# Filler matmuls in the PSUM accumulator bank between the projection jobs and the first attention units, with the accumulator clear moved after them

A Trainium2 kernel in raw Bass, reviewed for correctness before it was run.

## The reference

~~~python
import numpy as np
import jax
import jax.numpy as jnp
def _softmax(x, axis=-1):
    return jax.nn.softmax(x, axis=axis)
def _gelu(x):
    return jax.nn.gelu(x, approximate=True)
def _silu(x):
    return jax.nn.silu(x)
def _sigmoid(x):
    return jax.nn.sigmoid(x)
def _layernorm(x, axis=-1, eps=1e-05):
    m = jnp.mean(x, axis=axis, keepdims=True)
    v = jnp.var(x, axis=axis, keepdims=True)
    return (x - m) / jnp.sqrt(v + eps)
def _scatter_add(tgt, idx, src, axis=0):
    return tgt.at[idx].add(src)
def _segment_sum(src, seg, n):
    return jax.ops.segment_sum(src, seg, n)
kernel_name = 'mk_xattn_ffn_d1_seqx_r4_ca4cc9'
def setup_inputs(seed: int=0):
    np.random.seed(seed)
    _w = jnp.asarray
    def _rec_inputs():
        import jax
        import jax.numpy as jnp
        _rk = jax.random.key(seed)
        x = -0.0002928 + 1 * jax.random.normal(jax.random.fold_in(_rk, 1), (2, 512, 256), jnp.float32)
        _lenS = 512 - jax.random.randint(jax.random.fold_in(_rk, 7), (2,), 0, max(1, 512 // 4) + 1, jnp.int32)
        _lenS2 = 1024 - jax.random.randint(jax.random.fold_in(_rk, 8), (2,), 0, max(1, 1024 // 4) + 1, jnp.int32)
        _ctx_1024P = jax.random.normal(jax.random.fold_in(_rk, 11), (2, 16, 256), jnp.float32)
        _ctx_1024c = jax.random.dirichlet(jax.random.fold_in(_rk, 511), 0.3 * jnp.ones((16,), jnp.float32), (2, 1024))
        _ctx_1024t = jnp.einsum('bsk,bkd->bsd', _ctx_1024c, _ctx_1024P)
        _ctx_1024t = _ctx_1024t * jax.lax.rsqrt(jnp.mean(jnp.square(_ctx_1024t)) + 1e-12) * 0.953939
        ctx_1024 = -1.39393e-06 + 0.999914 * (_ctx_1024t + 0.3 * jax.random.normal(jax.random.fold_in(_rk, 611), (2, 1024, 256), jnp.float32))
        return (x, ctx_1024)
    x, ctx_1024 = _rec_inputs()
    def _L0_xattn_setup():
        import jax, jax.numpy as jnp
        import numpy as np
        D_EMB = 256
        N_HEAD = 16
        D_K = D_EMB // N_HEAD
        def _heads(x):
            B, S, _ = x.shape
            return x.reshape(B, S, N_HEAD, D_K).transpose(0, 2, 1, 3)
        key = jax.random.key(seed)
        ks = jax.random.split(key, 11)
        B, S = (2, 512)
        s = 1.0 / np.sqrt(D_EMB)
        inp = {'Q': jax.random.normal(ks[0], (B, S, D_EMB), jnp.float32), 'K': jax.random.normal(ks[1], (B, S, D_EMB), jnp.float32), 'V': jax.random.normal(ks[2], (B, S, D_EMB), jnp.float32), 'W_Q': jax.random.normal(ks[3], (D_EMB, D_EMB), jnp.float32) * s, 'b_Q': jax.random.normal(ks[4], (D_EMB,), jnp.float32) * s, 'W_K': jax.random.normal(ks[5], (D_EMB, D_EMB), jnp.float32) * s, 'b_K': jax.random.normal(ks[6], (D_EMB,), jnp.float32) * s, 'W_V': jax.random.normal(ks[7], (D_EMB, D_EMB), jnp.float32) * s, 'b_V': jax.random.normal(ks[8], (D_EMB,), jnp.float32) * s, 'W_O': jax.random.normal(ks[9], (D_EMB, D_EMB), jnp.float32) * s, 'b_O': jax.random.normal(ks[10], (D_EMB,), jnp.float32) * s}
        return inp
    _L0_xattn_all = _L0_xattn_setup()
    _L0_xattn_in = {k: v for k, v in _L0_xattn_all.items() if k in ('W_Q', 'b_Q', 'W_K', 'b_K', 'W_V', 'b_V', 'W_O', 'b_O')}
    del _L0_xattn_all
    def _L0_ffn_setup():
        import jax, jax.numpy as jnp
        import numpy as np
        D_MODEL = 256
        H_SHARED = 512
        H_ROUTED = 256
        N_EXPERTS = 8
        TOP_K = 2
        key = jax.random.key(seed)
        ks = jax.random.split(key, 8)
        B, T = (2, 512)
        sc_d = 1.0 / np.sqrt(D_MODEL)
        sc_hs = 1.0 / np.sqrt(H_SHARED)
        sc_hr = 1.0 / np.sqrt(H_ROUTED)
        return {'x': jax.random.normal(ks[0], (B, T, D_MODEL), dtype=jnp.float32), 'router_w': jax.random.normal(ks[1], (N_EXPERTS, D_MODEL), dtype=jnp.float32) * sc_d, 'router_bias': jnp.zeros((N_EXPERTS,), dtype=jnp.float32), 'sw1': jax.random.normal(ks[2], (D_MODEL, H_SHARED), dtype=jnp.float32) * sc_d, 'sw3': jax.random.normal(ks[3], (D_MODEL, H_SHARED), dtype=jnp.float32) * sc_d, 'sw2': jax.random.normal(ks[4], (H_SHARED, D_MODEL), dtype=jnp.float32) * sc_hs, 'ew1': jax.random.normal(ks[5], (N_EXPERTS, D_MODEL, H_ROUTED), dtype=jnp.float32) * sc_d, 'ew2': jax.random.normal(ks[6], (N_EXPERTS, H_ROUTED, D_MODEL), dtype=jnp.float32) * sc_hr}
    _L0_ffn_all = _L0_ffn_setup()
    _L0_ffn_in = {k: v for k, v in _L0_ffn_all.items() if k in ('router_w', 'router_bias', 'sw1', 'sw3', 'sw2', 'ew1', 'ew2')}
    del _L0_ffn_all
    return {'x': x, 'ctx_1024': ctx_1024, 'L0_xattn_W_Q': _L0_xattn_in['W_Q'], 'L0_xattn_b_Q': _L0_xattn_in['b_Q'], 'L0_xattn_W_K': _L0_xattn_in['W_K'], 'L0_xattn_b_K': _L0_xattn_in['b_K'], 'L0_xattn_W_V': _L0_xattn_in['W_V'], 'L0_xattn_b_V': _L0_xattn_in['b_V'], 'L0_xattn_W_O': _L0_xattn_in['W_O'], 'L0_xattn_b_O': _L0_xattn_in['b_O'], 'L0_ffn_router_w': _L0_ffn_in['router_w'], 'L0_ffn_router_bias': _L0_ffn_in['router_bias'], 'L0_ffn_sw1': _L0_ffn_in['sw1'], 'L0_ffn_sw3': _L0_ffn_in['sw3'], 'L0_ffn_sw2': _L0_ffn_in['sw2'], 'L0_ffn_ew1': _L0_ffn_in['ew1'], 'L0_ffn_ew2': _L0_ffn_in['ew2']}
def reference(x, ctx_1024, L0_xattn_W_Q, L0_xattn_b_Q, L0_xattn_W_K, L0_xattn_b_K, L0_xattn_W_V, L0_xattn_b_V, L0_xattn_W_O, L0_xattn_b_O, L0_ffn_router_w, L0_ffn_router_bias, L0_ffn_sw1, L0_ffn_sw3, L0_ffn_sw2, L0_ffn_ew1, L0_ffn_ew2):
    import jax
    import jax.numpy as jnp
    def _L0_xattn_ref(Q, K, V, W_Q, b_Q, W_K, b_K, W_V, b_V, W_O, b_O):
        import jax, jax.numpy as jnp
        import numpy as np
        D_EMB = 256
        N_HEAD = 16
        D_K = D_EMB // N_HEAD
        def _heads(x):
            B, S, _ = x.shape
            return x.reshape(B, S, N_HEAD, D_K).transpose(0, 2, 1, 3)
        q = _heads(Q @ W_Q.T + b_Q)
        k = _heads(K @ W_K.T + b_K)
        v = _heads(V @ W_V.T + b_V)
        scale = 1.0 / jnp.sqrt(jnp.asarray(D_K, q.dtype))
        scores = jnp.einsum('bhqd,bhkd->bhqk', q, k) * scale
        probs = jax.nn.softmax(scores, axis=-1)
        attn = jnp.einsum('bhqk,bhkd->bhqd', probs, v)
        B, H, S, d = attn.shape
        attn = attn.transpose(0, 2, 1, 3).reshape(B, S, H * d)
        return attn @ W_O.T + b_O
    def _L0_ffn_ref(x, router_w, router_bias, sw1, sw3, sw2, ew1, ew2):
        import jax, jax.numpy as jnp
        import numpy as np
        D_MODEL = 256
        H_SHARED = 512
        H_ROUTED = 256
        N_EXPERTS = 8
        TOP_K = 2
        B, T, C = x.shape
        xf = x.reshape(-1, C)
        shared_out = jax.nn.silu(xf @ sw1) * (xf @ sw3) @ sw2
        s = jax.nn.sigmoid((xf @ router_w.T).astype(jnp.float32))
        sel_scores = s + router_bias.astype(jnp.float32)
        _, topk_idx = jax.lax.top_k(sel_scores, TOP_K)
        s_sel = jnp.take_along_axis(s, topk_idx, axis=1)
        denom = s_sel.sum(axis=1, keepdims=True)
        gates = jnp.where(denom > 1e-09, s_sel / (denom + 1e-09), 1.0 / TOP_K).astype(x.dtype)
        one_hot = jax.nn.one_hot(topk_idx, N_EXPERTS, dtype=x.dtype)
        comb = jnp.einsum('nke,nk->ne', one_hot, gates)
        h = jax.nn.gelu(jnp.einsum('nd,edh->neh', xf, ew1), approximate=False)
        y = jnp.einsum('neh,ehd->ned', h, ew2)
        routed_out = jnp.einsum('ned,ne->nd', y, comb)
        return (shared_out + routed_out).reshape(B, T, C)
    x = x + _L0_xattn_ref(_layernorm(x, axis=-1), ctx_1024, ctx_1024, L0_xattn_W_Q, L0_xattn_b_Q, L0_xattn_W_K, L0_xattn_b_K, L0_xattn_W_V, L0_xattn_b_V, L0_xattn_W_O, L0_xattn_b_O)
    x = x + _L0_ffn_ref(_layernorm(x, axis=-1), L0_ffn_router_w, L0_ffn_router_bias, L0_ffn_sw1, L0_ffn_sw3, L0_ffn_sw2, L0_ffn_ew1, L0_ffn_ew2)
    return x
_drawn_inputs = setup_inputs
def setup_inputs(seed=0):
    import zlib
    import numpy as np
    out = dict(_drawn_inputs(seed))
    spreads = {'L0_ffn_router_bias': (0.0, 0.1)}
    factors = {}
    for name, (base, spread) in spreads.items():
        noise = np.random.default_rng([zlib.crc32(name.encode()), seed]).standard_normal(out[name].shape)
        drawn = base * np.exp(spread * noise) if base else spread * noise
        out[name] = jnp.asarray(drawn.astype(out[name].dtype))
    for name, factor in factors.items():
        out[name] = (out[name] * factor).astype(out[name].dtype)
    return out
~~~

## The kernel before

This version passed the check below.

Parts that the change does not touch are left out, as marked.

~~~python
from contextlib import ExitStack
import concourse.bass as bass
from concourse import mybir
F32 = mybir.dt.float32
F32R = mybir.dt.float32r
BF16 = mybir.dt.bfloat16
I32 = mybir.dt.int32
ALU = mybir.AluOpType
ACT = mybir.ActivationFunctionType
AX = mybir.AxisListType
P = 128
B, S, T, D = 2, 512, 1024, 256
NH, DK = 16, 16
NE, HS = 8, 512
HT = HS // P
N = 512
KT = D // P
GH = 4
NG = B * NH // GH
HG = NH // GH
QT = S // P
KP = T // P // 2
UG = GH * KP
NU = NG * UG
H_FIRST = 9
LEAD = 22
TERMS = 3
HP = P // 2
RSTEP = HP // DK
BIAS_ROW = TERMS
ZERO_ROW = BIAS_ROW + 2 * RSTEP
DVE_ENDS = 6
WARM = 16
EPS = 1e-5
PARTS_RING = 6
SLOTS = 3
PR = 8
EARLY = NE
NTL = EARLY + NE + 9
XW = D + 1
XV = 8
NQ = (NTL + 1) // 2
SHARED = EARLY // 2
YR = 6
EW = 8
EXPERT = 2048
LOADS = ((0, 2), (2, 4), (4, EARLY), (8, 10), (10, 12), (12, 18), (18, NTL))
def xattn_ffn(nc, x, ctxT, wqT, wkT, wvT, woP, smalls, bias_rows, sw1, sw3, sw2, ew1, ew2, out):
    splits = [("w", 0), ("c", 0, 0), ("c", 0, 1), ("w", 1), ("w", 2), ("c", 1, 0), ("c", 1, 1)]
    jobs = [("K", 0, 0, 0), ("T", 0, 0, 0), ("T", 0, 1, 0), ("K", 0, 0, 1), ("Q", 0, 0, 0)]
    jobs += [("K", 0, 1, 0), ("K", 0, 1, 1), ("Q", 0, 1, 0)]
    jobs += [("V", 0, i, 0) for i in range(4)] + [("T", 1, 0, 0), ("T", 1, 1, 0)]
    for m in range(2):
        jobs += [("K", 1, m, 0), ("K", 1, m, 1), ("Q", 1, m, 0)]
    jobs += [("V", 1, i, 0) for i in range(4)]
    NJ = len(jobs)
    kq_jobs = [j for j in jobs if j[0] in "KQ"]
    kq_of = {j: c for c, j in enumerate(kq_jobs)}
    def job_frees(i, upto):
        return sum(1 for n in range(upto) if n % 4 == i)
    def around_unit(n):
        todo = []
        if n >= 4:
            q = n // 4 - 1
            if q < NU // 4:
                todo += [("pv", q, n % 4 // 2, n % 2)]
        big, r = n // UG, n % UG
        if r == 11 and big + 1 < NG:
            todo += [("negmax", big + 1)]
        g = big - 1
        if 0 <= g < NG:
            if r == 3:
                todo += [("evac", g)]
            if r == (11 if g < DVE_ENDS else 6) and g < NG - 1:
                todo += [("recip", g)]
            if g == DVE_ENDS and r == 11:
                todo += [("sums", g)]
            if g == DVE_ENDS and r == 12:
                todo += [("norm", g)]
        g = big - 2
        if 0 <= g < DVE_ENDS:
            if r == 5:
                todo += [("sums", g)]
            if r == 9:
                todo += [("norm", g)]
        if n == (HG + 1) * UG + 13:
            todo += [("oproj_part", 0, i // 2, i % 2) for i in range(2 * HG - 2)] + [("oproj", 0)]
        i = n - (NG - 1) * UG - H_FIRST
        if 0 <= i < 8:
            todo += [("h_part", 0, i // KT, i % KT) if i < 4 else ("oproj_part", 1, i // 2 - 2, i % 2)]
        r = n - (NG - 2) * UG
        if 1 <= r <= 4:
            todo += [("stats2", 0, r - 1)]
        if r == 5:
            todo += [("var2", 0)]
        if r == 9:
            todo += [("norm2", 0)]
        if r == 12:
            todo += [("xpose2", 0)]
        if 14 <= r <= 17:
            todo += [("logits", 0, r - 14)]
        for at, kind in ((18, ("router", 0)), (20, ("choose", 0, 0)), (20, ("choose", 0, 1)), (22, ("rank", 0)),
                         (23, ("place", 0, 0)), (23, ("place", 0, 1)), (29, ("experts", 0)), (30, ("gates", 0))):
            if r == at:
                todo += [kind]
        return todo
    steps = [("stats", 0), ("rstd", 0), ("split", 0), ("split", 1), ("norm1", 0), ("split", 2), ("split", 3)]
    steps += [("job", 0), ("job", 1), ("job", 2), ("mid", 0), ("mid", 1), ("mid", 2), ("job", 3), ("mid", 3)]
    steps += [("job", 4), ("mid", 4), ("split", 4), ("job", 5), ("mid", 5), ("stats", 1), ("rstd", 1)]
    steps += [("job", 6), ("mid", 6), ("job", 7), ("mid", 7), ("norm1", 1), ("job", 8), ("job", 9)]
    steps += [("split", 5), ("split", 6), ("job", 10)]
    beside_max = {0: [11], 2: [12, 13], 4: [14], 6: [15], 8: [16], 10: [17], 12: [18], 13: [19],
                  15: [20], 17: [21], 19: [22], 21: [23]}
    for m in range(LEAD):
        steps.append(("max", m))
        steps += [("job", n) for n in beside_max.get(m, [])]
        if m == 3:
            steps += [("mid", 12), ("mid", 13)]
        if m == UG + 1:
            steps.append(("negmax", 0))
    steps.append(("clear",))
    for n in range(NU + 6):
        if n < NU:
            steps.append(("unit", n, n + LEAD if n + LEAD < NU else None))
        steps += around_unit(n)
    pairs = [(tb, k) for tb in range(2) for k in range(HT)]
    steps += [("oproj_part", 1, 2, 0), ("turn_sums",), ("recip", NG - 1), ("oproj_part", 1, 2, 1), ("sums", NG - 1)]
    steps += [("h", 0), ("norm", NG - 1), ("h_up", 0), ("h_lo", 0), ("h_part", 1, 0, 0), ("h_part", 1, 0, 1)]
    steps += [("h_part", 1, 1, 0), ("oproj", 1), ("h_part", 1, 1, 1), ("h", 1), ("h_part", 2, 0, 0), ("h_part", 2, 0, 1)]
    steps += [("stats2", 1, t) for t in range(4)] + [("var2", 1), ("h_part", 2, 1, 0), ("tx", 0), ("tx_lo", 0)]
    steps += [("h_part", 2, 1, 1), ("h", 2), ("h_up", 1), ("gelu_table",), ("th", 0), ("norm2", 1), ("tx", 1)]
    steps += [("tx_lo", 1), ("tt", 0), ("h_up", 2), ("xpose2", 1), ("th", 1), ("tt_lo", 0), ("tx", 2), ("h_lo", 1)]
    steps += [("exp_table",)] + [("logits", 1, t) for t in range(4)] + [("router", 1), ("silu_table",), ("ty", 0)]
    steps += [("tt", 1), ("h_part", 3, 0, 0), ("h_part", 3, 0, 1), ("h_part", 3, 1, 0), ("h_part", 3, 1, 1)]
    steps += [("choose", 1, 0), ("choose", 1, 1), ("tx_lo", 2), ("tt_lo", 1), ("rank", 1), ("h", 3), ("gelu_table",)]
    steps += [("th", 2), ("place", 1, 0), ("place", 1, 1), ("ty", 1), ("h_up", 3), ("tx", 3), ("tx_lo", 3), ("tt", 2)]
    steps += [("tt_lo", 2), ("silu_table",), ("h_mm", 4), ("h", 4), ("gelu_table",), ("h_lo", 2), ("h_lo", 3), ("th", 3)]
    steps += [("ty", 2), ("y", 0, 0), ("h_up", 4), ("y", 0, 1), ("experts", 1), ("tt", 3), ("add_y", 0, 0), ("tt_lo", 3)]
    steps += [("y", 0, 2), ("y", 0, 3), ("silu_table",), ("ty", 3), ("add_y", 0, 1), ("h_lo", 4), ("gates", 1)]
    steps += [("h_mm", 5), ("h", 5), ("h_up", 5), ("h_lo", 5), ("h_mm", 6), ("h", 6), ("tx", 4), ("gelu_table",), ("tx_lo", 4)]
    steps += [("h_up", 6), ("tx", 5), ("th", 4), ("tx_lo", 5), ("h_lo", 6)]
    for q in range(6, NQ + 3):
        for kind, r in (("tx", q), ("th", q - 1), ("tt", q - 2), ("ty", q - 3)):
            if SHARED <= r < NQ:
                steps.append((kind, r))
                if kind in ("tx", "tt"):
                    steps.append((kind + "_lo", r))
        if 0 <= q - NQ + 1 < 4:
            steps.append(("combine", 0, q - NQ + 1))
    steps.append(("silu_table",))
    steps += [("h_mm", 7), ("h", 7), ("h_up", 7), ("h_lo", 7)]
    steps += [("y_part", k) for k in range(HT)] + [("add_y", 1, 0), ("add_y", 1, 1)]
    steps += [("combine", 1, t) for t in range(4)]
    def tiles_of(q):
        return range(2 * q, min(2 * q + 2, NTL))
    def width(q):
        return D * len(tiles_of(q))
    ring_at = {}
    for st in steps:
        if st[0] == "unit" and st[2] is not None:
            ring_at[("max", st[2])] = len(ring_at)
        if st[0] in ("max", "xpose2", "rank") or st == ("negmax", 0) or st[0] == "h_mm":
            ring_at[("h", st[1]) if st[0] == "h_mm" else st] = len(ring_at)
        if st[0] == "oproj_part" and st[2:] == (0, 0):
            ring_at[("oproj", st[1])] = len(ring_at)
        if st[0] == "sums" and DVE_ENDS <= st[1] < NG - 1:
            ring_at[st] = len(ring_at)
        if st == ("y", 0, 0) or st == ("y_part", 0):
            ring_at[("y", 0 if st[0] == "y" else 1)] = len(ring_at)
        if st[0] == "logits" and st[2] == 0:
# ... lines 171 to 180 left out
    ALL_TILES = len(tile_at)
    def tiles_upto(n):
        return tile_at[("score", n, 1)] + 1
    NSW = 6
    NCH = NSW + 2 * NE
# ... lines 186 to 194 left out
    with ExitStack() as ctx:
        def sb(name, shape, dt):
            return ctx.enter_context(nc.sbuf_tensor(name, shape, dt))
        def sem(name):
            return ctx.enter_context(nc.semaphore(name))
        psum = ctx.enter_context(nc.psum_tensor("psum", [P, 8, N], F32))
        bank = [psum[:, i, :] for i in range(8)]
        acc = bank[3]
        x_sb = sb("x_sb", [P, 8, D], F32)
        EWT = sb("EWT", [P, 2 * NE, 1024], F32R)
        R1 = EWT[:, 0:8, :]
        SWH = sb("SWH", [P, NSW, 1024], F32R)
        WH = sb("WH", [P, 10, N], F32R)
        XT = sb("XT", [P, 8, N], F32R)
        PB = sb("PB", [P, PR, 2 * N], F32)
        VA = sb("VA", [P, B, 8, NH, DK + 1], F32)
        S2 = sb("S2", [P, 4, 1024], F32R)
        slots = [(t[:, i:i + 2, :], t[:, i + 2:i + 4, :]) for t, i in ((EWT, 12), (S2, 0), (EWT, 8))]
        QS = [q.rearrange("p a b -> p (a b)").rearrange("p (j t) -> p j t", j=GH) for q, _ in slots]
        KS = [k.rearrange("p a b -> p (a b)").rearrange("p (j t) -> p j t", j=GH) for _, k in slots]
        RAW = sb("RAW", [P, 2, N], F32)
        TMP = sb("TMP", [P, 3, N], F32)
        RU = sb("RU", [P, N], F32R)
# ... lines 218 to 224 left out
        ident = sb("ident", [P, P], F32)
        identb = sb("identb", [P, P], BF16)
        identr = sb("identr", [P, P], F32R)
        selr = sb("selr", [P, P], F32R)
# ... lines 229 to 256 left out
        WK, WQ, WV = 0, 1, 2
# ... lines 258 to 260 left out
        U = [TMP[:, 0, :], TMP[:, 1, :]]
        RC = TMP[:, 2, :]
# ... lines 263 to 270 left out
        xgv = va[0][:, 0:XV * XW].rearrange("p (n c) -> p n c", c=XW)
        xgp = late[:, 4 * XW:14 * XW].rearrange("p (n c) -> p n c", c=XW)
        def rows_of(lo, hi):
            return xgp[:, lo - XV:hi - XV] if XV <= lo < XV + 10 else xgv[:, lo % (XV + 10):(hi - 1) % (XV + 10) + 1]
        ys = [va[1][:, i * N:(i + 1) * N] for i in range(4)] + [TMP[:, i, :] for i in range(2)]
        hs = [RAW[:, i, :] for i in range(2)]
        xb = [[WH[:, 2 * i + u, :] for u in range(2)] for i in range(2)]
        hb = [[WH[:, 4 + 2 * i + u, :] for u in range(2)] for i in range(2)]
        yk = PB[:, 0:4, 0:N].rearrange("p t (k n) -> p t k n", k=2)
        work = [xnf[:, 4 * (1 - b) * XW:4 * (2 - b) * XW] for b in range(B)]
        lower = sb("lower", [P, P], BF16)
        ones = identb
        before = sb("before", [P, NE, NE], F32)
        steps128 = sb("steps128", [P, 4], F32)
        rows128 = sb("rows128", [P, NE + 1], F32)
        spare = sb("spare", [P, NTL], F32)
        ids = sb("ids", [P, 2 * B, 4], F32)
        column = sel
        kept = va[0][:, XV * XW:]
        gk = kept[:, 0:16].rearrange("p (b k t) -> p b k t", b=B, k=2)
        pos = kept[:, 16:32].bitcast(I32).rearrange("p (b i) -> p b i", b=B)
        texp = kept[:, 32:49].bitcast(I32)
        sidx = kept[:, 49:49 + NTL].bitcast(I32)
        left, left_row = kept[:, 74:82], kept[:, 82:90]
        both_b = kept[:, 92:108].bitcast(BF16).rearrange("p (t e) -> p t e", e=NE)
        rt = [w[:, 0:10 * 4 * NE].rearrange("p (i t e) -> p i t e", i=10, e=NE) for w in work]
        qs_d = [nc.dram_tensor(f"qs_d{m}", (B, 2, 2, DK, GH, N) if m == 0 else (B, 2, DK, 2, GH, N), F32,
                               kind="Internal").ap() for m in range(2)]
        xs_d = nc.dram_tensor("xs_d", (NTL * P, XW), F32, kind="Internal").ap()
        ys_d = nc.dram_tensor("ys_d", (NTL * P + 2 * B * S, D), F32, kind="Internal").ap()
        ks_d = [nc.dram_tensor(f"ks_d{m}", (B, 2, 2, 2, DK, GH, N) if m == 0 else (B, 2, 2, DK, 2, GH, N), F32,
                               kind="Internal").ap() for m in range(2)]
        ld_x = [sem(f"ld_x{b}") for b in range(B)]
        ld_ctx = [sem(f"ld_ctx{i}") for i in range(3)]
        ld_w = [sem(f"ld_w{w}") for w in range(3)]
        ld_wo = sem("ld_wo")
        ld_small = sem("ld_small")
        ld_rows = sem("ld_rows")
        consts = sem("consts")
        const_step = sem("const_step")
        one_row = sem("one_row")
        one_sum = sem("one_sum")
        ks_init = sem("ks_init")
        qs_init = sem("qs_init")
        acc_zero = sem("acc_zero")
        var_ready = sem("var_ready")
        rstd_guess = sem("rstd_guess")
        dve_chain = sem("dve_chain")
        xn_ready = sem("xn_ready")
        split_hi = sem("split_hi")
        w_lo = sem("w_lo")
        ctx_lo = [sem(f"ctx_lo{b}") for b in range(B)]
        pool_split = sem("pool_split")
        rw_split = sem("rw_split")
        pool_chain = sem("pool_chain")
        jobs_done = sem("jobs_done")
        job_free = [sem(f"job_free{i}") for i in range(4)]
        xt_hi = sem("xt_hi")
        kq_hi = sem("kq_hi")
        kq_full = sem("kq_full")
        kq_lo = sem("kq_lo")
        kq_stored = [sem(f"kq_stored{c}") for c in range(len(kq_jobs))]
        stk_loaded = [sem(f"stk_loaded{i}") for i in range(SLOTS)]
        bias_loaded = [sem(f"bias_loaded{i}") for i in range(2)]
        ring_full = sem("ring_full")
        ring_empty = [sem(f"ring_empty{i}") for i in range(2)]
        negm_ready = sem("negm_ready")
        scores_done = sem("scores_done")
        exp_done = sem("exp_done")
        pv_done = sem("pv_done")
        u_ready = sem("u_ready")
        a_hi = sem("a_hi")
        a_lo = sem("a_lo")
        bo_added = sem("bo_added")
        wraw_loaded = [sem(f"wraw_loaded{i}") for i in range(2)]
        w_split = sem("w_split")
        t2_hi = sem("t2_hi")
        rt_logits = sem("rt_logits")
        su_loaded = sem("su_loaded")
        su_recip = sem("su_recip")
        su_split = sem("su_split")
        consts_r = sem("consts_r")
        ru_loaded = sem("ru_loaded")
        ru_zero = sem("ru_zero")
        rc_scaled = sem("rc_scaled")
        rc_ready = sem("rc_ready")
        exp_zero = sem("exp_zero")
        rt_exp = sem("rt_exp")
        h_full = sem("h_full")
        h_free = sem("h_free")
        g_ready = sem("g_ready")
# ... lines 362 to 415 left out
        def _(sp):
# ... lines 417 to 426 left out
            def wait_parts(c):
                n = jobs.index(kq_jobs[c])
                sp.wait_ge(job_free[n % 4], n // 4 + 1)
                if c >= PARTS_RING:
                    sp.wait_ge(kq_lo, c - PARTS_RING + 1)
# ... lines 432 to 516 left out
            def sums_in(g):
# ... lines 518 to 521 left out
                for i in range(2):
                    sp.dma_start(raw(RU[DK + i::32, :]), raw(rsum_hl[:, i, :])).then_inc(ru_loaded, 16)
            def copy_x(b):
                sp.wait_ge(xn_ready, 12 + 4 * b)
# ... lines 526 to 582 left out
        def _(pool):
            pool.memset(exp_in[:, :], 0.0).then_inc(exp_zero, 1)
            pool.memset(mhalf[:, :], -0.5).then_inc(const_step, 1)
            for t in (ident, identb, sel):
                pool.memset(t[:, :], 0.0).then_inc(const_step, 1)
            pool.memset(one_rows[:, :], 0.0).then_inc(const_step, 1)
            pool.wait_ge(const_step, 5)
            for k in range(4):
                pool.affine_select(out=one_rows[:, k:k + 1], in_=one_rows[:, k:k + 1], compare_op=ALU.not_equal,
                                   fill=1.0, base=-(HP * (k // 2) + BIAS_ROW + RSTEP * (k % 2)), pattern=[[0, 1]],
                                   channel_multiplier=1).then_inc(one_row, 1)
            for t in (ident, identb):
                pool.affine_select(out=t[:, :], in_=t[:, :], compare_op=ALU.not_equal, fill=1.0, base=0,
                                   pattern=[[-1, P]], channel_multiplier=1).then_inc(consts, 1)
            sv = sel[:, :].rearrange("p (a i) -> p a i", a=4)
            pool.affine_select(out=sv, in_=sv, compare_op=ALU.not_equal, fill=1.0, base=-DK,
                               pattern=[[-32, 4], [0, 32]], channel_multiplier=1).then_inc(const_step, 1)
            pool.wait_ge(const_step, 6)
            pool.affine_select(out=sv, in_=sv, compare_op=ALU.not_equal, fill=1.0, base=-DK - 1,
                               pattern=[[-32, 4], [0, 32]], channel_multiplier=1).then_inc(consts, 1)
            pool.memset(raw(RU[:, :]), 0.0).then_inc(ru_zero, 1)
            pool.wait_ge(consts, 3)
            pool.tensor_scalar(identr[:, :], ident[:, :], 1.0, 1.0, ALU.mult, ALU.mult).then_inc(consts_r, 1)
# ... lines 606 to 612 left out
            for st in steps:
                if st[0] == "rstd":
                    guess_rstd(1 + st[1], slice(4 * st[1], 4 * st[1] + 4))
                elif st[0] == "job" and jobs[st[1]][0] in "KQ" and kq_of[jobs[st[1]]] >= PARTS_RING:
                    n, c = st[1], kq_of[jobs[st[1]]]
                    pool.wait_ge(kq_full, c - PARTS_RING + 1)
                    pool.wait_ge(job_free[n % 4], n // 4 + 1)
                    pool.tensor_tensor(parts[c % PARTS_RING][:, 1, :], kq_sum[c % 2],
                                       raw(parts[c % PARTS_RING][:, 0, :]), ALU.subtract).then_inc(kq_lo, 1)
# ... lines 622 to 655 left out
            def split_chunk(c):
# ... lines 657 to 659 left out
                else:
                    s = c - NSW
                    hi, lo = EWT[:, s, 0:N], EWT[:, s, N:]
                    if c == NSW:
                        pool.wait_ge(jobs_done, NJ)
                    if s == EW:
                        pool.wait_ge(scores_done, tiles_upto(UG * (NG - 2) - 1))
# ... lines 667 to 697 left out
            pool.tensor_copy(ids[:, :, :], ids_i).then_inc(order_consts, 1)
            pool.affine_select(out=lower[:, :], in_=lower[:, :], compare_op=ALU.is_gt, fill=0.0, base=0,
                               pattern=[[1, P]], channel_multiplier=-1).then_inc(order_consts, 1)
            pool.affine_select(out=before[:, :, :], in_=before[:, :, :], compare_op=ALU.is_gt, fill=0.0, base=0,
                               pattern=[[1, NE], [-1, NE]], channel_multiplier=0).then_inc(order_consts, 1)
            pool.wait_ge(order_consts, 13)
# ... lines 704 to 757 left out
        def _(act):
# ... lines 759 to 767 left out
            def job(n):
# ... lines 769 to 772 left out
                if kind == "V":
                    act.wait_ge(jobs_done, n + 1)
                    act.activation(VA[:, b, 2 * m:2 * m + 2, :, 0:DK],
                                   bank[n % 4].rearrange("p (t h d) -> p t h d", t=2, h=NH), ACT.Copy)\
                       .then_inc(job_free[n % 4], 1)
                if kind in "KQ":
                    c = kq_of[jobs[n]]
# ... lines 780 to 782 left out
                    if c >= PARTS_RING:
# ... lines 784 to 790 left out
                        act.activation(parts[c % PARTS_RING][:, 0, :], bank[n % 4][:, :], ACT.Identity,
                                       bias=kq_bias(kind, m)).then_inc(job_free[n % 4], 1)
                    else:
                        act.activation(parts[c][:, 0, :], bank[n % 4][:, :], ACT.Identity,
# ... lines 795 to 853 left out
            for st in steps:
# ... lines 855 to 860 left out
                elif st[0] == "evac" and st[1] < DVE_ENDS:
# ... lines 862 to 865 left out
                    elif g == 0:
                        act.wait_ge(acc_zero, 1)
                        act.wait_ge(kq_lo, len(kq_jobs) - PARTS_RING)
                    act.activation(U[g % 2], acc, ACT.Copy).then_inc(u_ready, 1)
                elif st[0] == "norm" and st[1] < DVE_ENDS:
                    g = st[1]
                    act.wait_ge(rc_ready, g + 1)
                    if g == 0:
                        act.wait_ge(jobs_done, NJ)
                    if g == HG:
                        act.wait_ge(ring_full, ring_at[("oproj", 0)] + 1)
# ... lines 877 to 913 left out
        def _(dve):
# ... lines 915 to 945 left out
            def job(n):
                kind, b, m, tb = jobs[n]
                if kind == "T":
                    i = 2 * b + m
                    dve.wait_ge(xt_hi, i + 1)
                    dve.tensor_tensor(xt_hl[1][:, m, b, :], bank[n % 4][:, :], raw(xt_hl[0][:, m, b, :]),
                                      ALU.subtract).then_inc(job_free[n % 4], 1)
                if kind in "KQ" and kq_of[jobs[n]] < PARTS_RING:
                    c = kq_of[jobs[n]]
                    dve.wait_ge(kq_hi, c + 1)
                    hi, lo = parts[c][:, 0, :], parts[c][:, 1, :]
                    dve.scalar_tensor_tensor(out=lo, in0=bank[n % 4][:, :], scalar=kq_bias(kind, m), in1=raw(hi),
                                             op0=ALU.add, op1=ALU.subtract).then_inc(job_free[n % 4], 1)
            bc = lambda v: v.broadcast_to([P, 4, NE])
            def per_token(b, i):
# ... lines 961 to 1135 left out
                   .then_inc(texp_ready, 1)
            def tiles_f(b):
                return work[b][:, 96:104]
            def combine(b, t):
                dve.wait_ge(yk_loaded[t], 16 * (b + 1))
                dst = x_sb[:, 4 * b + t, :]
                for k in range(2):
                    last = dve.scalar_tensor_tensor(out=dst, in0=yk[:, t, k], scalar=gk[:, b, k, t:t + 1], in1=dst,
                                                    op0=ALU.mult, op1=ALU.add)
                    if k == 0:
                        link(last)
                last.then_inc(combined, 1)
            def group(kind, q):
                w = width(q)
                if kind == "tx_lo":
                    dve.wait_ge(x_hi, q + 1)
                    i, last = tiles_of(q)[0], tiles_of(q)[-1] + 1
                    dve.tensor_tensor(sidx[:, i:last], rows_of(i, last)[:, :, D], spare[:, i:last], ALU.max)
                    hi, lo = xb[q % 2]
                    dve.tensor_tensor(lo[:, 0:w], bank[0][:, 0:w], raw(hi[:, 0:w]), ALU.subtract).then_inc(x_lo, 1)
                else:
                    dve.wait_ge(h_hi, q + 1)
                    hi, lo = hb[q % 2]
                    dve.tensor_tensor(lo[:, 0:w], bank[2][:, 0:w], raw(hi[:, 0:w]), ALU.subtract).then_inc(h_lo, 1)
            def ring_wait(st):
                dve.wait_ge(ring_full, ring_at[st] + 1)
            def maxima(m):
                g, r = m // UG, m % UG
                if r == 0 and g >= 2:
                    dve.wait_ge(negm_ready, g - 1)
                ring_wait(("max", m))
                k0 = 4 + 2 * (ring_at[("max", m)] % 2)
                dve.tensor_reduce(negm[:, g % 2, r // QT, r % QT:r % QT + 1],
                                  psum[:, k0:k0 + 2, :].rearrange("p a n -> p (a n)"), AX.X, ALU.max, negate=True)\
                   .then_inc(slot_empty(("max", m)), 1)
            def xt_low(i, b, src):
                dve.wait_ge(t2_hi, 2 * b + i + 1)
                return dve.tensor_tensor(xt_hl[1][:, i, b, :], src, raw(xt_hl[0][:, i, b, :]), ALU.subtract)
            dve.memset(raw(QS[0][:, :, :]), 0.0).then_inc(qs_init, 1)
            dve.wait_ge(one_row, 4)
            dve.tensor_reduce(one_col[:, :], one_rows[:, :], AX.X, ALU.add).then_inc(one_sum, 1)
            for st in steps:
                if st[0] == "mid":
                    job(st[1])
                elif st[0] == "clear":
                    dve.wait_ge(job_free[3], job_frees(3, NJ))
                    dve.memset(acc, 0.0).then_inc(acc_zero, 1)
                elif st[0] == "split" and splits[st[1]][:2] != ("c", 1):
                    split_low(st[1])
                elif st[0] == "stats":
                    dve.wait_ge(ld_x[st[1]], 16)
                    for t in range(4 * st[1], 4 * st[1] + 4):
                        last = dve.bn_stats(stats[:, t, :], x_sb[:, t, :])
                    link(last)
                    variances(st[1])
                elif st[0] == "norm1":
                    refine_rstd(1 + st[1], slice(4 * st[1], 4 * st[1] + 4))
                    for t in range(4 * st[1], 4 * st[1] + 4):
                        normalise(t)
                elif st[0] == "stats2":
                    b, t = st[1:]
                    dve.wait_ge(*freed(("oproj", b)))
                    link(dve.bn_stats(stats[:, 4 * b + t, :], x_sb[:, 4 * b + t, :]))
                elif st[0] == "var2":
                    variances(st[1])
                elif st[0] == "norm2":
                    b = st[1]
                    if b == 1:
                        dve.wait_ge(bias_loaded[(NG - 1) % 2], 64 * (NG // 2))
                    refine_rstd(3 + b, slice(4 * b, 4 * b + 4))
                    for t in range(4 * b, 4 * b + 4):
                        normalise(t)
                elif st[0] == "evac" and st[1] >= DVE_ENDS:
                    g = st[1]
                    dve.wait_ge(pv_done, 4 * (g + 1) * KP)
                    dve.wait_ge(rc_ready, g - 1)
                    dve.tensor_copy(U[g % 2], acc).then_inc(u_ready, 1)
                elif st[0] == "norm" and st[1] >= DVE_ENDS:
                    g = st[1]
                    dve.wait_ge(*(freed(("sums", g)) if g < NG - 1 else (sums_read, 1)))
                    bias = bv_sb[:, g % HG:g % HG + 1]
                    dve.tensor_scalar(ao[g % HG][0], RC, bias, None, ALU.add).then_inc(a_hi, 1)
                    dve.wait_ge(a_hi, g + 1)
                    dve.scalar_tensor_tensor(out=ao[g % HG][1], in0=RC, scalar=bias, in1=raw(ao[g % HG][0]),
                                             op0=ALU.add, op1=ALU.subtract).then_inc(a_lo, 1)
                elif st[0] == "xpose2":
                    b = st[1]
                    ring_wait(st)
                    xt_low(0, b, ring_bank(st, 0))
                    xt_low(1, b, ring_bank(st, 1)).then_inc(slot_empty(st), 1)
                elif st[0] == "router":
# ... lines 1227 to 1285 left out
        def _(pe):
            def product(dst, a_hl, b_hl, first=True, last=True):
                for i, (u, v) in enumerate(((0, 0), (0, 1), (1, 0))):
                    r = pe.matmul(dst, a_hl[u], b_hl[v], start=first and i == 0, stop=last and i == 2)
                return r
            def job(n):
                kind, b, m, tb = jobs[n]
                o = bank[n % 4]
                if n >= 4:
                    pe.wait_ge(job_free[n % 4], n // 4)
                if kind == "T":
                    pe.wait_ge(xn_ready, 4 * b + 4)
# ... lines 1298 to 1306 left out
                elif kind == "Q":
                    pe.wait_ge(w_lo, 2)
                    for kt in range(KT):
                        t = jobs.index(("T", b, kt, 0))
                        pe.wait_ge(job_free[t % 4], t // 4 + 1)
                    for kt in range(KT):
                        r = product(o[:, :], [w[:, kt, m * P:(m + 1) * P] for w in w_hl[WQ]],
# ... lines 1314 to 1331 left out
            def tile_wait(t):
                if t < 3:
                    pe.wait_ge(job_free[t], job_frees(t, NJ))
                else:
                    pe.wait_ge(exp_done, t - 2)
            def score(n, i):
# ... lines 1338 to 1342 left out
                pe.matmul(bank[t % 3], KS[s][rows, j, kp * P:(kp + 1) * P], QS[s][rows, j, :],
                          start=True, stop=True).then_inc(scores_done, 1)
            def maxima(m, half):
                g, r = m // UG, m % UG
                s, j, qt = g % SLOTS, r // QT, r % QT
                rows = slice(half * HP, (half + 1) * HP)
                return pe.matmul(ring_bank(("max", m), half), QS[s][rows, j, qt * P:(qt + 1) * P],
                                 KS[s][rows, j, :], start=True, stop=True)
            def stack_wait(g):
                pe.wait_ge(stk_loaded[g % SLOTS], stack_count(g))
# ... lines 1353 to 1420 left out
            for _ in range(WARM):
                pe.matmul(bank[3], identb[:, :], RU[:, :].bitcast(BF16)[:, 0:N], start=True, stop=True)
            for st in steps:
                if st[0] == "job":
# ... lines 1425 to 1447 left out
                elif st[0] == "negmax":
                    g = st[1]
                    if g:
                        tile_wait(tile_at[st])
                        o, turned = bank[tile_at[st] % 3], scores_done
                    else:
                        ring_wait(st)
                        o, turned = ring_bank(st), ring_full
                    pe.wait_ge(negm_ready, g + 1)
                    pe.wait_ge(consts_r, 2)
                    for qt in range(QT):
                        last = pe.matmul(o[0:2 * GH, qt * P:(qt + 1) * P],
                                         nhl[:, g % 2, qt].rearrange("p c j -> p (c j)"), identr[:, :],
                                         start=True, stop=True)
                    last.then_inc(turned, 1)
                elif st[0] == "pv":
                    q, kk, ch = st[1:]
                    cols = slice(ch * N // 2, (ch + 1) * N // 2)
                    g, kp = q // KP, q % KP
                    if kk == 0 and ch == 0:
                        pe.wait_ge(exp_done, tiles_upto(4 * q + 3))
                        if kp == 0:
                            if g:
                                pe.wait_ge(u_ready, g)
                            else:
                                pe.wait_ge(acc_zero, 1)
                    b, hg = g // HG, g % HG
                    for j in range(GH):
                        last = pe.matmul(acc[32 * j:32 * j + DK + 1, cols], VA[:, b, kp + KP * kk, GH * hg + j, :],
                                         PB[:, (4 * q + j) % PR, kk * N:(kk + 1) * N][:, cols],
                                         start=(kp == kk == ch == 0), stop=(kp == KP - 1 and kk == ch == 1))
                    last.then_inc(pv_done, 1)
                elif st[0] == "sums":
                    g = st[1]
                    if g == NG - 1:
                        pe.wait_ge(su_recip, NG)
                        for t in range(4):
                            r = pe.transpose(bank[1][:, t * P:(t + 1) * P], RC[:, t * P:(t + 1) * P], ident[:, :])
                        r.then_inc(sums_spread, 1)
                        continue
                    if st in tile_at:
                        tile_wait(tile_at[st])
                        o, filled = bank[tile_at[st] % 3], scores_done
                    else:
                        ring_wait(st)
                        o, filled = ring_bank(st), ring_full
                    pe.wait_ge(ru_loaded, 32 * (g + 1))
                    pe.matmul(o[:, :], selr[:, :], RU[:, :], start=True, stop=True).then_inc(filled, 1)
                elif st[0] == "turn_sums":
                    pe.wait_ge(exp_done, ALL_TILES)
                    pe.wait_ge(u_ready, NG)
                    for t in range(4):
                        r = pe.transpose(bank[0][:, t * P:(t + 1) * P], U[(NG - 1) % 2][:, t * P:(t + 1) * P], ident[:, :])
                    r.then_inc(sums_turned, 1)
                elif st[0] in ("oproj_part", "oproj"):
                    b, hg, banks = (*st[1:3], (st[3],)) if st[0] == "oproj_part" else (st[1], HG - 1, range(2))
                    if st[2:] == (0, 0):
                        pe.wait_ge(pool_split, 1)
                        ring_wait(("oproj", b))
                    pe.wait_ge(a_lo, HG * b + hg + 1)
                    for i in banks:
                        o = ring_bank(("oproj", b), i)
                        for t in range(2):
                            t0 = (2 * i + t) * P
                            last = product(o[:, t * D:(t + 1) * D], [a[:, t0:t0 + P] for a in ao[hg]],
                                           [w[:, hg, :] for w in wo_hl], t == 0 and hg == 0, t == 1 and hg == HG - 1)
                    if st[0] == "oproj":
                        last.then_inc(ring_full, 1)
                elif st[0] == "xpose2":
                    b = st[1]
                    pe.wait_ge(xn_ready, 8 + 4 * b + 4)
                    ring_wait(st)
                    for i in range(2):
                        for t in range(4):
                            r = pe.transpose(ring_bank(st, i)[:, t * P:(t + 1) * P],
                                             xn[:, 4 * b + t, i * P:(i + 1) * P], ident[:, :])
                    r.then_inc(ring_full, 1)
                elif st[0] == "logits":
                    b, t = st[1:]
                    if t == 0:
                        pe.wait_ge(rw_split, 1)
                        pe.wait_ge(*freed(("xpose2", b)))
                        ring_wait(("router", b))
                    o = ring_bank(("router", b))
                    for kt in range(KT):
                        r = product(o[:, t * NE:(t + 1) * NE], [v[:, kt, b, t * P:(t + 1) * P] for v in xt_hl],
                                    [rw[:, u, kt, :] for u in range(2)], kt == 0, kt == KT - 1)
                    if t == 3:
                        r.then_inc(ring_full, 1)
                elif st[0] == "h_mm":
                    p = st[1]
                    ring_wait(("h", p))
                    for i in range(2):
                        for kt in range(KT):
# ... lines 1542 to 1583 left out
                elif st[0] == "rank":
# ... lines 1585 to 1589 left out
                    for t in range(4):
                        pe.matmul(o[:, t * NE:(t + 1) * NE], lower[:, :], both_b[:, t, :], start=True, stop=t == 0)
                        for i in range(t):
                            pe.matmul(o[:, t * NE:(t + 1) * NE], ones[:, :], both_b[:, i, :], start=False, stop=i == t - 1)
# ... lines 1594 to 1600 left out
_OUTS = [((1024, 256), 'float32')]
def kernel(**inputs):
# ... lines 1603 to 1634 left out
    for name, v in data.items():
        v = _np.ascontiguousarray(v)
        arrays[f"in_{name}_dram"] = v
        args.append(nc.dram_tensor(f"in_{name}_dram", v.shape, _mybir.dt.from_np(v.dtype), kind="ExternalInput").ap())
    args.append(nc.dram_tensor("out_0_dram", (B * S, D), F32, kind="ExternalOutput").ap())
# ... lines 1640 to 1643 left out
~~~

## The change

The tensor engine has thin stretches between the last projection job and the first P·V products, and its clock drops when it is idle. The change issues four pairs of dummy bf16 matmuls into bank 3, which is free until the first P·V product. They reuse the operands of the opening warm-up, `identb` and the zeroed `RU`. The vector engine's clear of the accumulator moves behind the last pair, under a new semaphore `filled_up`.

~~~diff
--- before.py
+++ after.py
@@ -30,8 +30,9 @@
 BIAS_ROW = TERMS
 ZERO_ROW = BIAS_ROW + 2 * RSTEP
 DVE_ENDS = 6
 WARM = 16
+FILLS = 4
 EPS = 1e-5
 PARTS_RING = 6
 SLOTS = 3
 PR = 8
@@ -117,12 +118,16 @@
         if m == 3:
             steps += [("mid", 12), ("mid", 13)]
         if m == UG + 1:
             steps.append(("negmax", 0))
-    steps.append(("clear",))
+    steps.append(("fill", 0))
     for n in range(NU + 6):
         if n < NU:
             steps.append(("unit", n, n + LEAD if n + LEAD < NU else None))
+        if n < FILLS - 1:
+            steps.append(("fill", n + 1))
+        if n == FILLS - 2:
+            steps.append(("clear",))
         steps += around_unit(n)
     pairs = [(tb, k) for tb in range(2) for k in range(HT)]
     steps += [("oproj_part", 1, 2, 0), ("turn_sums",), ("recip", NG - 1), ("oproj_part", 1, 2, 1), ("sums", NG - 1)]
     steps += [("h", 0), ("norm", NG - 1), ("h_up", 0), ("h_lo", 0), ("h_part", 1, 0, 0), ("h_part", 1, 0, 1)]
@@ -312,8 +317,9 @@
         one_sum = sem("one_sum")
         ks_init = sem("ks_init")
         qs_init = sem("qs_init")
         acc_zero = sem("acc_zero")
+        filled_up = sem("filled_up")
         var_ready = sem("var_ready")
         rstd_guess = sem("rstd_guess")
         dve_chain = sem("dve_chain")
         xn_ready = sem("xn_ready")
@@ -1177,9 +1183,9 @@
             for st in steps:
                 if st[0] == "mid":
                     job(st[1])
                 elif st[0] == "clear":
-                    dve.wait_ge(job_free[3], job_frees(3, NJ))
+                    dve.wait_ge(filled_up, FILLS)
                     dve.memset(acc, 0.0).then_inc(acc_zero, 1)
                 elif st[0] == "split" and splits[st[1]][:2] != ("c", 1):
                     split_low(st[1])
                 elif st[0] == "stats":
@@ -1492,8 +1498,14 @@
                         ring_wait(st)
                         o, filled = ring_bank(st), ring_full
                     pe.wait_ge(ru_loaded, 32 * (g + 1))
                     pe.matmul(o[:, :], selr[:, :], RU[:, :], start=True, stop=True).then_inc(filled, 1)
+                elif st[0] == "fill":
+                    if st[1] == 0:
+                        pe.wait_ge(job_free[3], job_frees(3, NJ))
+                    for _ in range(2):
+                        r = pe.matmul(acc, identb[:, :], RU[:, :].bitcast(BF16)[:, 0:N], start=True, stop=True)
+                    r.then_inc(filled_up, 1)
                 elif st[0] == "turn_sums":
                     pe.wait_ge(exp_done, ALL_TILES)
                     pe.wait_ge(u_ready, NG)
                     for t in range(4):
~~~

## The check

The check is the build for the chip, then a run in the instruction-level simulator with its race detector on. The run must end, and the outputs must be finite and agree with the reference within bounds. The ways it can end:

A. it passes
B. a data race: two accesses to the same memory (SBUF, PSUM or DRAM) that nothing orders, a PSUM bank conflict among them
C. a semaphore race: a wait that different increments can meet, or an increment or clear that is not ordered with a wait and can change what the wait sees
D. deadlock or hang: instructions wait on each other for ever, whether the build finds the cycle, the simulator stops, or the run times out
E. NaN or inf turns up in an output or on the way
F. wrong values: finite, but they differ from the reference by more than the check allows
G. a read of memory that was never written or still holds another tile's data, or an access out of bounds
H. the build refuses the kernel: no space, an operand or instruction that the hardware rules do not allow, or a check of the builder such as low-precision accumulation
I. the chip stops the program with an error

## The review, before the run

**Bank 3, entering the fills.** The last projection jobs on bank 3 are n = 3, 7, 11, 15, 19, 23. With NJ = 24, `job_frees(3, NJ)` is 6. Fill 0 waits `pe.wait_ge(job_free[3], job_frees(3, NJ))`, the condition the clear used before. It is the full total, so no subset of increments can meet it. Later fills follow in PE order.

**Bank 3, leaving the fills.** The schedule is fill 0, unit 0, fill 1, unit 1, fill 2, unit 2, fill 3, clear. Each fill step increments `filled_up` once, on the second of its two matmuls, giving 4. DVE waits `filled_up` ≥ FILLS = 4 before `dve.memset(acc, 0.0)`. The first `pv` is emitted at n = 4 and waits `acc_zero` ≥ 1. ACT's first `evac` also waits `acc_zero`. No two engines meet in the bank.

**Deadlock.**
- Fill 0 needs ACT to evacuate job 23. That step precedes every unit and needs only `jobs_done`, which PE has already raised.
- DVE reaches the clear after the maxima of units 0 to 2 (m = 22, 23, 24). PE issues those before fill 3.
- PE can therefore free and refill its ring slots up to fill 3, and unit 3 does not depend on the clear being late.
- ACT needs no `acc_zero` for the exponentials of units 0 to 3. The eight PB slots cover n = 0 to 7. No cycle appears.

**Ordering lost by the edit.** DVE no longer waits `job_free[3]` directly, but `filled_up` implies it through PE. V written by ACT is still ordered before `pv`: PE waits the final `job_free` of banks 0 to 2 in `tile_wait`, and of bank 3 in fill 0.

**PSUM written-bits and values.** Every fill is `start=True, stop=True` over all 128 partitions and 512 columns, so no group stays open. `RU` is zero then, and the memset follows anyway. The first `pv` of each quadrant still starts its own group, so the extra set bits do no harm (the Trainium skill's "PSUM — Partial Sum Buffer" describes clearing per bank and quadrant).

**RU.** Pool zeroes it once. The next writer is the DMA in `sums_in(g)`, which feeds the sums after group 0 has been evacuated. That evacuation follows `pv_done`, which follows `acc_zero`, which follows the fills, so the write is ordered.

**Shapes and dtypes.** The operands are the warm-up's: `identb[:, :]` and `RU[:, :].bitcast(BF16)[:, 0:N]`, into 512 fp32 columns of one bank. One more semaphore is unlikely to be one too many.

**Least trusted place: `identb`.** `ones = identb` means the same tensor becomes an all-ones matrix before `rank`. Its only visible PE uses before the change were the warm-up and, as `ones`, `rank`. The fills extend the identity's read life past job 23, to just after unit 2.

The rewrite is not shown. The 13 increments of `order_consts` suggest that Pool does it just before `pool.wait_ge(order_consts, 13)`. The waits visible near it are in `split_chunk`:
- `pool.wait_ge(jobs_done, NJ)` is met by job 23, before fill 0, so it does not order the fills.
- `pool.wait_ge(scores_done, tiles_upto(UG * (NG - 2) - 1))`, unit 95, would order them, if that chunk runs first.

A rewrite placed after the first fourteen chunks may also be ordered through `wraw_loaded`. RAW has two buffers, so later chunk loads must wait for earlier splits, including those behind `jobs_done`. Those loads are probably interleaved with SP work that waits on attention units.

If the rewrite sits ahead of the expert chunks, it may be an unordered write against the fills' reads. Values would not change, because `RU` is zero, but the race detector would object. `rank` runs only at unit 118, so a late placement is natural.

Chances: A 56, B 36, C 1, D 2, E 1, F 1, G 1, H 2, I 0.
Forecast: A

## The result

The version failed with a data race.

~~~text
RaceCondition: Single-core race (core 0)
READ(identb) without proper synchronization with prior op WRITE(identb) which is Pool instruction #60, but this READ is only synchronized with Pool instructions through #45.
Prior Instruction I-500 :  PL Memset wait:S[jobs_done]>=1 out=[dt.bfloat16@identb_set:[[128, 128], [1, 128]]] mode=Const constant=16256  update:S[order_consts]++1
Current Instruction I-3059 :  PE Matmult wait:S[job_free3]>=6 out=[dt.float32@psum_set+1536:[[4096, 128], [1, 512]]] in=[dt.bfloat16@RU_set:[[1024, 128], [1, 512]], dt.bfloat16@identb_set:[[128, 128], [1, 128]]] start_tensor_calc=True stop_tensor_calc=True tile_size=(128, 128) tile_position=(0, 0) 
~~~

## The repair

A later version passed the same check. Against the failing version:

~~~diff
--- before.py
+++ after.py
@@ -1497,19 +1497,19 @@
                     else:
                         ring_wait(st)
                         o, filled = ring_bank(st), ring_full
                     pe.wait_ge(ru_loaded, 32 * (g + 1))
                     pe.matmul(o[:, :], selr[:, :], RU[:, :], start=True, stop=True).then_inc(filled, 1)
                 elif st[0] == "fill":
                     if st[1] == 0:
                         pe.wait_ge(job_free[3], job_frees(3, NJ))
                     for _ in range(2):
-                        r = pe.matmul(acc, identb[:, :], RU[:, :].bitcast(BF16)[:, 0:N], start=True, stop=True)
+                        r = pe.matmul(acc, identr[:, :], RU[:, :], start=True, stop=True)
                     r.then_inc(filled_up, 1)
                 elif st[0] == "turn_sums":
                     pe.wait_ge(exp_done, ALL_TILES)
                     pe.wait_ge(u_ready, NG)
                     for t in range(4):
                         r = pe.transpose(bank[0][:, t * P:(t + 1) * P], U[(NG - 1) % 2][:, t * P:(t + 1) * P], ident[:, :])
                     r.then_inc(sums_turned, 1)
                 elif st[0] in ("oproj_part", "oproj"):
                     b, hg, banks = (*st[1:3], (st[3],)) if st[0] == "oproj_part" else (st[1], HG - 1, range(2))
~~~

## Why

**The fault.** `ones = identb` gives one tensor two contents. Pool first builds an identity in it (`for t in (ident, identb): pool.affine_select(...)`). Later Pool overwrites it with ones for the ranking matmuls. The tool message shows that overwrite: a Pool Memset of `identb_set` with constant 16256, which is the bf16 pattern 0x3F80, or 1.0. The wait printed with it is `jobs_done>=1`, and it adds one to `order_consts`.

Before the change, the printed reads of the identity form were the `WARM` matmuls. PE issues them ahead of its steps, so the first finished job implies that they are over. A wait of `jobs_done>=1` was enough to protect them.

The change adds eight later readers, four fill steps of two matmuls each:

`r = pe.matmul(acc, identb[:, :], RU[:, :].bitcast(BF16)[:, 0:N], start=True, stop=True)`

The first of them waits for `job_free3>=6`. With 24 jobs, bank 3 serves n = 3, 7, 11, 15, 19 and 23, so the sixth increment comes after job 23. The Memset's own wait is met by the first job, so beyond it only Pool's earlier work can hold it back. Nothing in the change makes it wait for the fills: the only new wait on `filled_up` is the one DVE takes before the clear.

Nor do the fills wait for the Memset. `job_free[3]` comes from the engines that evacuate the projection banks. Everything PE had waited for by then carried it through Pool instruction #45 only, and the Memset is #60. In the simulated run the Memset came first, so the tool reports the fill's read as unordered after that write. The report names fill 0's wait and `psum_set+1536`, which is bank 3 at 512 fp32 columns per bank.

**The repair.** One line differs:

`r = pe.matmul(acc, identr[:, :], RU[:, :], start=True, stop=True)`

- The weights become `identr`. Pool writes it once at the start, with `.then_inc(consts_r, 1)`, and no printed line writes it again.
- PE is already ordered after that write. The step `("negmax", 0)` is emitted at m = UG + 1 = 17, inside the LEAD = 22 loop and so before fill 0, and it executes `pe.wait_ge(consts_r, 2)`.
- `RU[:, :]` replaces the bf16 view because the weights are now float32r, the dtype `RU` is declared with. It still covers 512 columns and zeros, so the output is still one bank of zeros. This half does not touch the ordering.

This is a cure. The fills no longer read the tensor that changes its contents, and `identb` returns to the lifetime that the Memset's wait was written for. The `filled_up` count, the moved clear and the waits for bank 3 are the same in both versions.

**Not settled.** The Memset's source line is left out, so its place among Pool's other work is known only by its number and its wait. The report shows one pair. The other fill matmuls add no wait of their own, but whether each was exposed too is not shown, because PE waits in units 0 to 2 come between them. Making the Memset wait for all four increments of `filled_up` would also order the pair, provided that nothing the fills need comes after the Memset on Pool; not run. What float32r fills cost or gain in time against bf16 is not shown.

## On a chip

By the code, the race would not change results on a chip: the other operand, `RU`, is all zeros at that point, `identb` holds only 0 or 1.0 before, during and after the overwrite, and DVE then clears the bank with `dve.memset(acc, 0.0)`. The checker objects to a real missing order whose effect is hidden by the zeros; this rests on reading the code and was not run on a chip.

## The review in hindsight

The review named the cause and chose another letter. It called `identb` the least trusted place, saw that "The fills extend the identity's read life past job 23", placed the rewrite on Pool near `order_consts`, and gave B 36 against 56 for A.

The step that went wrong is "`rank` runs only at unit 118, so a late placement is natural." That takes the time of the consumer as evidence for the time of the producer. A constant may be prepared at any time after its last reader, and before the change the last printed reader of the identity was the warm-up. The remark that a later placement "may also be ordered through `wraw_loaded`" was conditional on the same unproved position.

The Memset and its wait are in lines left out, and missing them is no failing. The printed code still pointed to B. The only added wait on `filled_up` is `dve.wait_ge(filled_up, FILLS)`, so the change gave Pool no notice of the new reads. The review itself had found that the visible `jobs_done` wait does not order the fills, and the one printed wait that would is at unit 95. With no line closing the suspicion, it should have decided the forecast.

The other checks, on bank 3, the semaphore counts and the wait cycles, agree with the run of the repaired version, which keeps them.

## What to carry to other kernels

When a change adds a late reader of an existing constant or scratch tensor, look for every alias of it and every later write, and ask what makes that write wait for the new reader. A wait that was strong enough for the old last reader, such as `jobs_done>=1` behind the warm-up, does not stretch by itself. An unordered read whose value cannot matter can still fail the race check. A tensor that is written once and already waited for by the same engine is the safer operand for filler work.
